# A change to a kernel

A Trainium2 kernel in raw Bass. Each change is traced through the code before it is run; then its result is given, and at the end why.

## The inputs

The reference program's inputs, by name, type and shape:

~~~text
x: float32 [8, 2048, 64]
adj: int32 [2048, 2048]
L0_gnn_W: float32 [64, 64]
L0_gnn_a: float32 [128, 2048]
L1_gnn_Wh: float32 [4, 64, 64]
L1_gnn_bh: float32 [4, 64]
L1_gnn_Wo: float32 [64, 256]
L1_gnn_bo: float32 [64]
L1_gnn_gamma: float32 [64]
L1_gnn_beta: float32 [64]
L2_gnn_weight: float32 [64, 64]
L2_gnn_a: float32 [128, 1]
L3_gnn_W: float32 [64, 64]
L3_gnn_a: float32 [128]
~~~

## The kernel

This version passes the check below. Parts that the changes do not touch are left out, as marked.

~~~python
import concourse.bass as bass
from concourse import mybir
from contextlib import ExitStack
F32 = mybir.dt.float32
F32R = mybir.dt.float32r
BF16 = mybir.dt.bfloat16
I32 = mybir.dt.int32
ALU = mybir.AluOpType
ACT = mybir.ActivationFunctionType
X_AXIS = mybir.AxisListType.X
B, N, D = 8, 2048, 64
P = 128
NB = N // P
H = 4
BANK = 512
NC = N // BANK
HALF = N // 2
MASKED = -1.0e30
EMPTY = -1.0e29
EPS = 1e-5
SIDE_AT = 2
UNITS = 7
GAT2, ADD1, ADD2 = H, H + 1, H + 2
SLOPES = {ADD1: 0.01, ADD2: 0.2}
CH = NB // NC
RING = 3
PROJ = {GAT2: 0, 0: 1, 1: 0, 2: 1, 3: 0}
class Row:
    def __init__(self, unit, t, hn, k):
        self.unit, self.t, self.hn, self.k = unit, t, hn, k
        self.gat = unit <= GAT2
class Segment:
    def __init__(self, units, gap, carried, ahead, tasks):
# ... lines 34 to 37 left out
        if ahead:
            units = units + [(GAT2, 2)]
        for n, (unit, hn) in enumerate(units):
            if n and (gap == "all" or (gap == "last" and n == len(units) - 1)):
                self.rows += [None] * 3
            self.starts.append(len(self.rows))
            for t in range(NB if k < self.blocks else 2):
                row = Row(unit, t, hn, k)
                row.slot = 1 if k == self.blocks - 1 and k % RING == 0 else (k % self.blocks) % RING
                row.nth = n_gat if row.gat else n_add
                row.copier, row.count = [], []
                for q in range(NC):
                    by_dve = not row.gat and q % 2 == 1
                    row.copier.append("dve" if by_dve else "act")
                    row.count.append(dve_tiles if by_dve else act_tiles)
                    dve_tiles, act_tiles = dve_tiles + by_dve, act_tiles + (not by_dve)
                self.rows.append(row)
                n_gat, n_add, k = n_gat + row.gat, n_add + (not row.gat), k + 1
        blocks = [r for r in self.rows if r]
        for row in blocks:
            before = [r.k for r in blocks[:row.k] if r.slot == row.slot]
            row.slot_user = before[-1] if before else row.k - RING
            row.before = blocks[row.k - 1] if row.k else None
        own = [r for r in blocks if r.k < self.blocks]
        self.gats = sum(r.gat for r in own)
        self.adds = len(own) - self.gats
        self.act_tiles = sum(r.copier.count("act") for r in own)
        self.dve_tiles = sum(r.copier.count("dve") for r in own)
        self.steps = range(self.first, len(self.rows) + (0 if ahead else 2))
        for step, name, unit, c in tasks:
            self.tasks.setdefault(step, []).append((name, unit, c))
        assert all(k in ("before", "after") or k in self.steps for k in self.tasks), self.tasks.keys()
    def row(self, step):
        return self.rows[step] if 0 <= step < len(self.rows) else None
    def tally(self, *names):
        return sum(name in names for tasks in self.tasks.values() for name, _, _ in tasks)
def prologue():
    tasks = [("before", name, 0, c) for name in ("xn",) for c in range(NC)]
    tasks += [("before", name, 0, c) for c in range(NC) for name in ("proj", "hn")]
    for u in range(H - 1):
        for c in range(NC):
            tasks += [(NB * u + 2 + 3 * c, "proj", u + 1, c), (NB * u + 3 + 3 * c, "hn", u + 1, c)]
    tasks += [(NB * H + 2, name, GAT2, c) for c in range(NC) for name in ("z0", "z1", "proj", "hn")]
    return Segment([(0, 1), (1, 2), (2, 1), (3, 2)], "last", False, True, tasks)
def main_loop():
    tasks = []
    a1, h1, h2, h3, a2 = (NB * n for n in range(2, 7))
    for c in range(NC):
        n = CH * c
        tasks += [(2 + 3 * c, "xn", 0, c), (3 + 3 * c, "proj", 0, c), (4 + 3 * c, "hn", 0, c)]
        tasks += [(6 + n, "lna", GAT2, c), (9 + n, "lnb", GAT2, c), (11 + n, "lnc", GAT2, c)]
        tasks += [(14 + n, "xt", ADD1, c), (15 + n, "h", ADD1, c), (16 + n, "r", ADD1, c)]
        p1, n1 = ((17, 21), (25, 29), (30, 31), (a1 + 1, a1 + 3))[c]
        tasks += [(p1, "proj", 1, c), (n1, "hn", 1, c)]
        tasks += [(h1 + 2 + 2 * c, "ra", ADD1, c), (h1 + 5 + 2 * c, "rb", ADD1, c)]
        tasks += [(h1 + 2 * c, "proj", 2, c), (h1 + 1 + 2 * c, "hn", 2, c)]
        tasks += [(h1 + 8 + 3 * c, "xt", ADD2, c), (h1 + 9 + 3 * c, "h", ADD2, c), (h1 + 10 + 3 * c, "r", ADD2, c)]
        tasks += [(h2 + 4 + 2 * c, "proj", 3, c), (h2 + 5 + 2 * c, "hn", 3, c)]
        z = (h3 + 7, h3 + 11, a2 + 5, a2 + 9)[c]
        tasks += [(z, "z0", GAT2, c), (z + 1, "z1", GAT2, c)]
        m = (a2 + 1, a2 + 3, a2 + 7, a2 + 11)[c]
        tasks += [(m, "proj", GAT2, c), (m + 1, "hn", GAT2, c)]
        tasks += [(h3 + 4 + n, "close", h3 + n + 3, c), (a2 + 3 + n, "open", a2 + n + 3, c)]
        ra, rb = (a2 + 6 + n, a2 + 8 + n) if c < NC - 1 else ("after", "after")
        tasks += [(ra, "ra", ADD2, c), (rb, "rb", ADD2, c)]
    return Segment([(GAT2, 2), (0, 1), (ADD1, 0), (1, 2), (2, 1), (3, 2), (ADD2, 0)], None, True, True, tasks)
def epilogue():
    tasks = []
    a1, a2 = NB + 3, 2 * (NB + 3)
    for c in range(NC):
        n = CH * c
        tasks += [(min(n + 6 + m, a1 - 1), name, GAT2, c) for m, name in enumerate(("lna", "lnb", "lnc"))]
        tasks += [(min(n + 9 + m, a1 - 1), name, ADD1, c) for m, name in enumerate(("xt", "h", "r"))]
        tasks += [(min(a1 + n + 6 + m, a2 - 1), name, ADD1, c) for m, name in enumerate(("ra", "rb"))]
        tasks += [(min(a1 + n + 8 + m, a2 - 1), name, ADD2, c) for m, name in enumerate(("xt", "h"))]
        tasks += [(a2 - 1, "r", ADD2, c), (a1 + n + 3, "close", NB + n + 3, c)]
        ra, rb = (a2 + 6 + n, a2 + 7 + n) if c < NC - 1 else ("after", "after")
        tasks += [(ra, "ra", ADD2, c), (rb, "rb", ADD2, c)]
    return Segment([(GAT2, 2), (ADD1, 0), (ADD2, 1)], "all", True, False, tasks)
PROLOGUE, LOOP, EPILOGUE = prologue(), main_loop(), epilogue()
class Count:
    def __init__(self, sem, each):
        self.sem, self.each, self.n, self.batch = sem, each, 0, None
    def value(self, n=None):
        n = self.n if n is None else n
        return n if self.batch is None else self.batch * self.each + n
def enter_loop(counts, b):
    for c in counts:
        c.batch, c.start = b, c.n
def leave_loop(counts):
    for c in counts:
        assert c.n - c.start == c.each, (c.sem, c.n - c.start, c.each)
        c.batch, c.n = None, c.start + (B - 1) * c.each
def run_segments(eng, counts, run):
    run(PROLOGUE)
    with eng.Fori(0, B - 1) as b:
        enter_loop(counts, b)
        run(LOOP)
        leave_loop(counts)
    run(EPILOGUE)
def drain_link(eng):
    eng.drain()
def stand_alone_wait(eng, sem, value, gates):
    eng.wait_ge(sem, value)
    eng.sem_inc(gates, 1)
def norm_start(nc, dve, x, sq, sums, var, groups, var_ready):
    drain_link(dve)
    nc.vector.tensor_reduce(sums, x, axis=X_AXIS, op=ALU.add)
    drain_link(dve)
    nc.vector.scalar_tensor_tensor(out=x, in0=spread(sums, groups), scalar=-1.0 / D, in1=x,
                                   op0=ALU.mult, op1=ALU.add)
    drain_link(dve)
    nc.vector.tensor_tensor(sq, x, x, ALU.mult)
    drain_link(dve)
    nc.vector.tensor_reduce(var, sq, axis=X_AXIS, op=ALU.add)
    drain_link(dve)
    nc.vector.tensor_scalar(var, var, 1.0 / D, EPS, ALU.mult, ALU.add).then_inc(var_ready, 1)
def spread(v, groups):
    return v.unsqueeze(2).to_broadcast([P, groups, D])
def gated_sum_layer(nc, x, xt, adj, w, at, x1, mask, ident, half_power, diag, out_sem):
    BD = B * D
    PAIRS = B // 2
    JOUTER = 4
    ACCS = 5
    ctx = ExitStack()
    with ctx:
        def sb(name, shape, dt):
            return ctx.enter_context(nc.sbuf_tensor(name, shape, dt))
        def ps(name):
            return ctx.enter_context(nc.psum_tensor(name, [P, BANK], F32))
        def sem(name):
            return ctx.enter_context(nc.semaphore(name))
        xtp = sb("xtp", [P, PAIRS, N + 1], F32)
        w2 = sb("w2", [P, P], F32)
        hn = sb("hn", [P, NB, BD], F32)
        parts = sb("parts", [P, 3, NB, BD], BF16)
        rest = sb("rest", [P, 2, BD], F32)
# ... lines 175 to 211 left out
        def _(sp):
            sp.wait_ge(cleared, 2)
            sp.dma_start(w2[0:D, 0:D], w).then_inc(w_in, 16)
            sp.dma_start(w2[D:P, D:P], w).then_inc(w_in, 16)
            for pair in range(PAIRS):
                sp.dma_start(xtp[:, pair, 2:], xt[pair, :, 1:]).then_inc(xt_in, 16)
            for k in range(NB):
                for half in range(2):
                    if k >= 1:
                        sp.wait_ge(adj_used, 2 * k + half - 1)
                    sp.dma_start(adjb[:, half, :], adj[k * P:(k + 1) * P, half * HALF:(half + 1) * HALF])\
                      .then_inc(adj_in[half], 16)
        @block.gpsimd
        def _(pool):
# ... lines 226 to 233 left out
            for k in range(NB):
                pool.wait_ge(var_ready, k + 1)
                nc.gpsimd.tensor_tensor(st[:, 2, :], st[:, 1, :], half_power[:, 0:B],
                                        ALU.pow).then_inc(pow_done, 1)
        @block.tensor
        def _(pe):
            pe.wait_ge(w_in, 32)
            pe.wait_ge(xt_in, 16 * PAIRS)
            pe.wait_ge(id_ready, 4)
            for k in range(NB):
                if k >= 1:
                    pe.wait_ge(hn_copied, k)
                for pair in range(PAIRS):
                    last = nc.tensor.matmul(ph[:, pair * P:(pair + 1) * P],
                                            xtp[:, pair, 1 + k * P:1 + (k + 1) * P], w2[:],
                                            start=True, stop=True)
# ... lines 250 to 252 left out
                for pair in range(PAIRS):
                    last = nc.tensor.matmul(pshift[:, pair * P:(pair + 1) * P],
                                            xtp[:, pair, k * P:(k + 1) * P], w2[:],
                                            start=True, stop=True)
                last.then_inc(hs_ready, 1)
                pe.wait_ge(hn_copied, k + 1)
                last = nc.tensor.matmul(psum[:], ones[:], hn[:, k, :], start=(k == 0), stop=(k == NB - 1))
            last.then_inc(sum_ready, 1)
            for j in range(NB):
                pe.wait_ge(adj_used, 2 * j + 2)
                pe.wait_ge(parts_ready, j + 1)
                for i in range(JOUTER):
                    for part in range(3):
                        last = nc.tensor.matmul(acc[i][:], mask[:, j, i * P:(i + 1) * P],
                                                parts[:, part, j, :], start=(j == 0 and part == 0),
                                                stop=(j == NB - 1 and part == 2))
                    if j == NB - 1:
                        last.then_inc(acc_ready, 1)
            for i in range(JOUTER, NB):
                if i >= ACCS:
                    pe.wait_ge(acc_read, i - ACCS + 1)
                for j in range(NB):
                    for part in range(3):
                        last = nc.tensor.matmul(acc[i % ACCS][:], mask[:, j, i * P:(i + 1) * P],
                                                parts[:, part, j, :], start=(j == 0 and part == 0),
                                                stop=(j == NB - 1 and part == 2))
                last.then_inc(acc_ready, 1)
        @block.scalar
        def _(act):
# ... lines 282 to 284 left out
            for k in range(NB):
                act.wait_ge(h_ready, k + 1)
                nc.scalar.copy(hn[:, k, :], ph[:]).then_inc(hn_copied, 1)
                act.wait_ge(hs_ready, k + 1)
                nc.scalar.copy(parts[:, 0, k, :], pshift[:]).then_inc(part1, 1)
# ... lines 290 to 304 left out
        def _(dve):
            for k in range(NB):
                for half in range(2):
                    dve.wait_ge(adj_in[half], 16 * (k + 1))
                    nc.vector.tensor_scalar(mask[:, k, half * HALF:(half + 1) * HALF], adjb[:, half, :], 0,
                                            None, ALU.is_gt).then_inc(adj_used, 1)
                dve.wait_ge(part1, k + 1)
                r = rest[:, k % 2, :]
# ... lines 313 to 319 left out
            for i in range(NB):
# ... lines 321 to 330 left out
                nc.vector.tensor_tensor(t2[:].rearrange("p (b d) -> p b d", b=B),
                                        acc[i % ACCS][:].rearrange("p (b d) -> p b d", b=B), a2,
                                        ALU.mult).then_inc(acc_read, 1)
                drain_link(dve)
                nc.vector.tensor_tensor(t, t, t2[:], ALU.add)
# ... lines 336 to 349 left out
                dve.wait_ge(pow_done, i + 1)
                nc.vector.tensor_tensor(t3, t3, spread(st[:, 2, :], B), ALU.mult).then_inc(x1_ready, 1)
            for k in range(NB):
                nc.vector.tensor_scalar(mask[:, k, :], mask[:, k, :], -1.0, -MASKED, ALU.add, ALU.mult)
# ... lines 354 to 358 left out
def diagonal_blocks(mask):
    return bass.AP(mask[:].tensor, 0, [[NB * N, P], [N + P, NB], [1, P]])
def attention_layers(nc, x1, out, whd, bh, wod, bo, gamma, beta, w2, a2, w3, a3,
                     mask, ident, half_power, diag):
    ctx = ExitStack()
    with ctx:
        def sb(name, shape, dt):
            return ctx.enter_context(nc.sbuf_tensor(name, shape, dt))
        def sem(name):
            return ctx.enter_context(nc.semaphore(name))
# ... lines 369 to 379 left out
        hn = [sb(f"hn{i}", [P, NB, D], F32) for i in range(3)]
        rows = sb("rows", [P, RING, N], F32)
        sr = sb("sr", [P, N], F32)
        pt = sb("pt", [P, 2, N], F32)
        nm = sb("nm", [P, NB, 2], F32)
        rs = sb("rs", [P, NB], F32)
        rc = sb("rc", [P, NB], F32)
# ... lines 387 to 400 left out
        pss = ctx.enter_context(nc.psum_tensor("pss", [P, N], F32))
        tp = [ctx.enter_context(nc.psum_tensor(f"tp{i}", [P, BANK], F32)) for i in range(2)]
        po = ctx.enter_context(nc.psum_tensor("po", [P, BANK], F32))
        px = ctx.enter_context(nc.psum_tensor("px", [P, BANK], F32))
# ... lines 405 to 436 left out
        pv_ready = sem("pv_ready")
        out_read = sem("out_read")
# ... lines 439 to 441 left out
        CONSTS = 10
        ROWS = LOOP.blocks
        TASKS = LOOP.tally
        @block.sync
        def _(sp):
# ... lines 447 to 463 left out
            with sp.Fori(0, B - 1) as b:
                stand_alone_wait(sp, xn_psum, b * NC + 2 * NC, gates)
                sp.dma_start(xin[:], x1[bass.ds(b + 2, 1)].rearrange("o (k p) d -> p (o k) d", p=P))\
                  .then_inc(xin_in, 16)
                dst = out[bass.ds(b, 1)].rearrange("o (k p) d -> p (o k) d", p=P)
                for c in range(NC):
                    blocks = slice(c * CH, (c + 1) * CH)
                    stand_alone_wait(sp, x_done, b * NC + c + 1, gates)
                    sp.dma_start(dst[:, blocks, :], xb[:, blocks, :]).then_inc(x_out, 16)
                stand_alone_wait(sp, x_out, b * (16 * NC) + 16 * NC, gates)
                sp.dma_start(xb[:], x1[bass.ds(b + 1, 1)].rearrange("o (k p) d -> p (o k) d", p=P))\
                  .then_inc(xb_in, 16)
            dst = out[B - 1].rearrange("(k p) d -> p k d", p=P)
            for c in range(NC):
                blocks = slice(c * CH, (c + 1) * CH)
                sp.wait_ge(x_done, (B - 1) * NC + c + 1)
                sp.dma_start(dst[:, blocks, :], xb[:, blocks, :]).then_inc(x_out, 16)
            sp.wait_ge(x_out, B * 16 * NC)
            sp.wait_ge(xin_in, 16 * (B + 1))
        @block.gpsimd
        def _(pool):
# ... lines 485 to 490 left out
            counts = (norms, sr_c, tr_c, read_c, mr_c, diag_c)
            def wait(count, n=None):
                stand_alone_wait(pool, count.sem, count.value(n), gates)
            def run_task(segment, name, unit, c):
                blocks = slice(c * CH, (c + 1) * CH)
                if name in ("lna", "lnb", "ra"):
                    norms.n += 1
                    wait(norms)
                    nc.gpsimd.tensor_tensor(st[:, 2, blocks], st[:, 1, blocks], half_power[:, 0:CH], ALU.pow)\
                      .then_inc(pow_done, 1)
                elif name == "r":
                    sr_c.n += 1
                elif name in ("close", "open"):
                    last = [r for r in segment.rows if r and r.k == unit][0]
                    if last.gat:
                        wait(read_c, read_c.n + 2 * last.k + 2)
                    else:
                        wait(mr_c, mr_c.n + last.nth + 1)
                    view = diagonal_blocks(mask)[:, blocks, :]
                    nc.gpsimd.tensor_tensor(view, view, diag[:, blocks, :],
                                            ALU.add if name == "close" else ALU.subtract).then_inc(diag_set, 1)
                    diag_c.n += 1
            def mask_row(row):
                if row.t == 0:
                    wait(sr_c)
                if row.unit == ADD2 and row.t % CH == 0:
                    wait(diag_c)
                wait(tr_c, tr_c.n + NC * (row.slot_user + 1))
                nc.gpsimd.tensor_tensor(rows[:, row.slot, :], sr[:], mask[:, row.t, :], ALU.add)\
                  .then_inc(mr_ready, 1)
            def run_segment(segment):
                for task in segment.tasks.get("before", ()):
                    run_task(segment, *task)
                for s in segment.steps:
                    row = segment.row(s + 1)
                    if row and not row.gat and row.t > 0:
                        mask_row(row)
                    for task in segment.tasks.get(s, ()):
                        run_task(segment, *task)
                    if row and not row.gat and row.t == 0:
                        mask_row(row)
                for task in segment.tasks.get("after", ()):
# ... lines 533 to 538 left out
            run_segments(pool, counts, run_segment)
        @block.tensor
        def _(pe):
            xin_c = Count(xin_in, 16)
# ... lines 543 to 547 left out
            h2_c = Count(h2_ready, TASKS("proj"))
            hn_c = Count(hn_ready, TASKS("hn", "h"))
            lr_c = Count(lr_ready, TASKS("h"))
            sr_c = Count(sr_ready, TASKS("r"))
            read_c = Count(scores_read, ROWS * 2)
            exp_c = Count(exp_ready, ROWS)
            copied = {"act": Count(pt_act, LOOP.act_tiles), "dve": Count(pt_dve, LOOP.dve_tiles)}
            out_c = Count(out_read, ROWS)
            counts = (xin_c, xr_c, xn_c, xt_c, z_c, zt_c, h2_c, hn_c, lr_c, sr_c, read_c, exp_c, copied["act"],
                      copied["dve"], out_c)
            px_reader = [None]
            def wait(count, n=None):
                stand_alone_wait(pe, count.sem, count.value(n), gates)
            def wait_copy(row, q):
                count = copied[row.copier[q]]
                wait(count, count.n + row.count[q] + 1)
            def px_free():
                if px_reader[0] is not None:
                    wait(px_reader[0])
            def px_used(count):
                count.n += 1
                px_reader[0] = count
            def run_task(name, unit, c):
                cols = slice(c * BANK, (c + 1) * BANK)
                if name == "xn":
# ... lines 573 to 576 left out
                    for q in range(CH):
                        last = nc.tensor.transpose(px[0:D, q * P:(q + 1) * P], xin[:, c * CH + q, :], ident[:])
                    last.then_inc(xn_psum, 1)
                    px_used(xn_c)
                elif name == "xt":
# ... lines 582 to 584 left out
                    for q in range(CH):
                        last = nc.tensor.transpose(px[0:D, q * P:(q + 1) * P], xb[:, c * CH + q, :], ident[:])
                    last.then_inc(xt_psum, 1)
                    px_used(xt_c)
                elif name in ("z0", "z1"):
# ... lines 590 to 594 left out
                    for q in range(CH):
                        last = nc.tensor.transpose(px[:, q * P:(q + 1) * P],
                                                   z[:, c * CH + q, k * P:(k + 1) * P], ident[:])
                    last.then_inc(zt_psum, 1)
                    px_used(zt_c)
                elif name == "proj":
                    px_free()
                    if unit == GAT2:
                        wait(zt_c)
                        for k in range(2):
                            last = nc.tensor.matmul(px[:], wo[:, k, :], zt[:, c % 2, k, :],
                                                    start=(k == 0), stop=(k == 1))
                    else:
                        wait(xn_c)
                        last = nc.tensor.matmul(px[:], wh[:, unit, :], xt[:, cols], start=True, stop=True)
                    last.then_inc(proj_psum, 1)
                    px_used(h2_c)
                elif name == "hn":
                    px_free()
                    for q in range(CH):
                        last = nc.tensor.transpose(px[:, q * D:(q + 1) * D], hf[:, q * P:(q + 1) * P],
                                                   ident[D:P, D:P])
                    last.then_inc(hn_psum, 1)
                    px_used(hn_c)
                elif name == "h":
                    px_free()
                    wait(xt_c)
                    for q in range(CH):
                        last = nc.tensor.matmul(px[:, q * (D + 2):(q + 1) * (D + 2)], xc[:, q * P:(q + 1) * P],
                                                wl[:, unit - ADD1, :], start=True, stop=True)
                    last.then_inc(hn_psum, 1)
                    px_used(lr_c)
                    hn_c.n += 1
                elif name == "r":
                    px_free()
                    wait(lr_c)
                    for q in range(CH):
                        k = c * CH + q
                        last = nc.tensor.transpose(px[:, q * P:(q + 1) * P],
                                                   rt[:, k:k + 1].to_broadcast([P, P]), ident[:])
                    last.then_inc(right_psum, 1)
                    px_used(sr_c)
            def dot_products(row):
                i, rows_t = PROJ[row.unit], slice(row.t * P, (row.t + 1) * P)
                if row.t == 0:
                    wait(h2_c)
                for half in range(2):
                    if row.k:
                        wait(read_c, read_c.n + 2 * (row.k - 1) + half + 1)
                    for c in range(half * NC // 2, (half + 1) * NC // 2):
                        cols = slice(c * BANK, (c + 1) * BANK)
                        moving = ha[i][:, cols]
                        nc.tensor.matmul(pss[:, cols], ha[i][:, rows_t], moving, start=True, stop=False)
                        last = nc.tensor.matmul(pss[:, cols], hb[i][:, rows_t], moving, start=False, stop=True)
                    last.then_inc(scores_ready, 1)
            def run_segment(segment):
                for task in segment.tasks.get("before", ()):
                    run_task(*task)
                for s in segment.steps:
                    row, turned, summed = (segment.row(s - n) for n in range(3))
                    if row and row.gat:
                        dot_products(row)
                    if row and row.t == 0:
                        wait(hn_c)
                    for q in range(NC):
                        if q == (0 if row and not row.gat else SIDE_AT):
                            for task in segment.tasks.get(s, ()):
                                run_task(*task)
                        if turned:
                            if q == 0:
                                wait(exp_c, exp_c.n + turned.k + 1)
                            if q >= 2:
                                wait_copy(turned, q - 2)
                            elif turned.k:
                                wait_copy(turned.before, q + 2)
                            for r in range(CH):
                                jb = CH * q + r
                                last = nc.tensor.transpose(tp[q % 2][:, r * P:(r + 1) * P],
                                                           rows[:, turned.slot, jb * P:(jb + 1) * P], ident[:])
                            last.then_inc(tr_ready, 1)
                        if summed:
                            if q == 0:
                                wait_copy(summed, NC - 2)
                                wait_copy(summed, NC - 1)
                                if summed.k or out_c.n:
                                    wait(out_c, out_c.n + summed.k)
                            for jb in range(CH * q, CH * (q + 1)):
                                last = nc.tensor.matmul(po[:, 0:D], pt[:, summed.k % 2, jb * P:(jb + 1) * P],
                                                        hn[summed.hn][:, jb, :], start=(jb == 0),
                                                        stop=(jb == NB - 1))
                            if q == NC - 1:
                                last.then_inc(pv_ready, 1)
                for task in segment.tasks.get("after", ()):
                    run_task(*task)
                exp_c.n += segment.blocks
                out_c.n += segment.blocks
                read_c.n += 2 * segment.blocks
                copied["act"].n += segment.act_tiles
                copied["dve"].n += segment.dve_tiles
            pe.wait_ge(const_in, 16 * CONSTS)
            pe.wait_ge(slopes_set, 1)
            run_segments(pe, counts, run_segment)
        @block.scalar
        def _(act):
            xn_c = Count(xn_psum, TASKS("xn"))
            xt_c = Count(xt_psum, TASKS("xt"))
            zt_c = Count(zt_psum, TASKS("z0", "z1"))
            proj_c = Count(proj_psum, TASKS("proj"))
            hn_c = Count(hn_psum, TASKS("hn", "h"))
            right_c = Count(right_psum, TASKS("r"))
            sr_c = Count(sr_ready, TASKS("r"))
            lr_c = Count(lr_ready, TASKS("h"))
            read_c = Count(scores_read, ROWS * 2)
            tr_c = Count(tr_ready, ROWS * NC)
            pv_c = Count(pv_ready, ROWS)
            counts = (xn_c, xt_c, zt_c, proj_c, hn_c, right_c, sr_c, lr_c, read_c, tr_c, pv_c)
            def wait(count, n=None):
                stand_alone_wait(act, count.sem, count.value(n), gates)
            def next_of(count):
                count.n += 1
                wait(count)
            def run_task(name, unit, c):
                cols = slice(c * BANK, (c + 1) * BANK)
                blocks = slice(c * CH, (c + 1) * CH)
                if name == "xn":
                    next_of(xn_c)
                    nc.scalar.copy(xt[:, cols], px[0:D, :]).then_inc(xn_ready, 1)
                elif name == "xt":
                    next_of(xt_c)
                    nc.scalar.copy(xc[:], px[0:D, :]).then_inc(xt_ready, 1)
                elif name in ("z0", "z1"):
                    next_of(zt_c)
                    nc.scalar.copy(zt[:, c % 2, int(name[1]), :], px[:]).then_inc(zt_ready, 1)
                elif name == "proj":
                    i = PROJ[unit]
                    next_of(proj_c)
                    nc.scalar.copy(ha[i][0:D, cols], px[0:D, :])
                    nc.scalar.copy(hb[i][D:P, cols], px[D:P, :])
                    nc.scalar.copy(hf, px[D:P, :]).then_inc(h1_ready, 1)
                elif name == "hn":
                    next_of(hn_c)
                    nc.scalar.copy(hn[hn_of(unit)][:, blocks, :],
                                   px[:, 0:CH * D].rearrange("p (k d) -> p k d", d=D)).then_inc(hn_ready, 1)
                elif name == "h":
                    next_of(hn_c)
                    lr_c.n += 1
                    nc.scalar.copy(hn[hn_of(unit)][:, blocks, :],
                                   px[:, 0:CH * (D + 2)].rearrange("p (k d) -> p k d", d=D + 2)[:, :, 0:D])\
                      .then_inc(hn_ready, 1)
                elif name == "r":
                    next_of(right_c)
                    sr_c.n += 1
                    nc.scalar.mul(sr[:, cols], px[:], SLOPES[unit]).then_inc(sr_ready, 1)
            where = [None]
            def hn_of(unit):
                return [r.hn for r in where[0].rows if r and r.unit == unit][0]
            def copy_tile(row, q):
                if not row or row.copier[q] != "act":
                    return
                if q == 0 and (row.k >= 2 or pv_c.n):
                    wait(pv_c, pv_c.n + row.k - 1)
                wait(tr_c, tr_c.n + NC * row.k + q + 1)
                nc.scalar.copy(pt[:, row.k % 2, q * BANK:(q + 1) * BANK], tp[q % 2][:]).then_inc(pt_act, 1)
            def lift_row(row):
                slope = SLOPES[row.unit]
                if row.t == 0:
                    wait(lr_c)
                    wait(sr_c)
                for half in range(2):
                    cols = slice(half * HALF, (half + 1) * HALF)
                    wait(read_c, read_c.n + 2 * (row.k - 1) + half + 1)
                    nc.scalar.activation(pss[:, cols], sr[:, cols], ACT.Relu, scale=(1.0 - slope) / slope,
                                         bias=ls[:, row.unit - ADD1, row.t:row.t + 1]).then_inc(lift_ready, 1)
            def run_segment(segment):
                where[0] = segment
                for task in segment.tasks.get("before", ()):
                    run_task(*task)
                for s in segment.steps:
                    row, turned, following = segment.row(s), segment.row(s - 1), segment.row(s + 1)
                    additive = any(r and not r.gat for r in (row, following))
                    copy_tile(turned, 0)
                    copy_tile(turned, 1)
                    if additive:
                        for task in segment.tasks.get(s, ()):
                            run_task(*task)
                    if following and not following.gat:
                        lift_row(following)
                    if row:
                        wait(read_c, read_c.n + 2 * row.k + 2)
                        nc.scalar.activation(rows[:, row.slot, :], rows[:, row.slot, :], ACT.Exp, scale=-1.0,
                                             bias=nm[:, row.t, 1:2], accum_out=rs[:, row.t:row.t + 1])\
                          .then_inc(exp_ready, 1)
                    if not additive:
                        for task in segment.tasks.get(s, ()):
                            run_task(*task)
                    copy_tile(turned, 2)
                    copy_tile(turned, 3)
                for task in segment.tasks.get("after", ()):
                    run_task(*task)
                read_c.n += 2 * segment.blocks
                tr_c.n += NC * segment.blocks
                pv_c.n += segment.blocks
            run_segments(act, counts, run_segment)
        @block.vector
        def _(dve):
            h1_c = Count(h1_ready, TASKS("proj"))
            hn_c = Count(hn_ready, TASKS("hn", "h"))
            xb_c = Count(xb_in, 16)
            pow_c = Count(pow_done, TASKS("lna", "lnb", "ra"))
            diag_c = Count(diag_set, TASKS("open", "close"))
            scores_c = Count(scores_ready, LOOP.gats * 2)
            lift_c = Count(lift_ready, LOOP.adds * 2)
            mr_c = Count(mr_ready, LOOP.adds)
            tr_c = Count(tr_ready, ROWS * NC)
            pv_c = Count(pv_ready, ROWS)
            counts = (h1_c, hn_c, xb_c, pow_c, diag_c, scores_c, lift_c, mr_c, tr_c, pv_c)
            def wait(count, n=None):
                stand_alone_wait(dve, count.sem, count.value(n), gates)
            def next_of(count):
                count.n += 1
                wait(count)
            def each(v):
                return v[:].unsqueeze(1).to_broadcast([P, CH, D])
            def run_task(name, unit, c):
                cols = slice(c * BANK, (c + 1) * BANK)
                blocks = slice(c * CH, (c + 1) * CH)
                yc, xbc, sq = y[:, blocks, :], xb[:, blocks, :], tmp[:]
                sums, var, rstd = (st[:, n, blocks] for n in range(3))
                if name == "proj":
                    i = PROJ[unit]
                    next_of(h1_c)
                    nc.vector.tensor_tensor(ha[i][D:P, cols], px[D:P, :], hb[i][D:P, cols].bitcast(F32),
                                            ALU.subtract)
                    nc.vector.tensor_tensor(hb[i][0:D, cols], px[0:D, :], ha[i][0:D, cols].bitcast(F32),
                                            ALU.subtract).then_inc(h2_ready, 1)
                elif name == "hn":
                    hn_c.n += 1
                elif name == "h":
                    next_of(hn_c)
                    pair = px[:, 0:CH * (D + 2)].rearrange("p (k d) -> p k d", d=D + 2)
                    nc.vector.tensor_scalar(ls[:, unit - ADD1, blocks].unsqueeze(2), pair[:, :, D:D + 1],
                                            1.0 - SLOPES[unit], None, ALU.mult)
                    nc.vector.tensor_copy(rt[:, blocks].unsqueeze(2), pair[:, :, D + 1:D + 2])\
                      .then_inc(lr_ready, 1)
                elif name == "lna":
                    drain_link(dve)
                    nc.vector.scalar_tensor_tensor(out=yc, in0=yc, scalar=0.2, in1=yc, op0=ALU.mult,
                                                   op1=ALU.max)
                    norm_start(nc, dve, yc, sq, sums, var, CH, var_ready)
                elif name == "lnb":
                    next_of(pow_c)
                    nc.vector.tensor_tensor(yc, yc, spread(rstd, CH), ALU.mult)
                    drain_link(dve)
                    nc.vector.tensor_tensor(yc, yc, each(gam), ALU.mult)
                    drain_link(dve)
                    nc.vector.tensor_tensor(yc, yc, each(bet), ALU.add)
                    if c == 0:
                        xb_c.n += 16
                        wait(xb_c)
                    drain_link(dve)
                    nc.vector.tensor_tensor(xbc, xbc, yc, ALU.add)
                    norm_start(nc, dve, xbc, sq, sums, var, CH, var_ready)
                elif name in ("lnc", "rb"):
                    next_of(pow_c)
                    drain_link(dve)
                    nc.vector.tensor_tensor(xbc, xbc, spread(rstd, CH), ALU.mult)\
                      .then_inc(x_done if unit == ADD2 else x_ready, 1)
                elif name == "ra":
                    drain_link(dve)
                    nc.vector.tensor_tensor(xbc, xbc, yc, ALU.add)
                    norm_start(nc, dve, xbc, sq, sums, var, CH, var_ready)
            def masked_scores(row):
                if row.gat:
                    if row.slot_user >= 0 or tr_c.n:
                        wait(tr_c, tr_c.n + NC * (row.slot_user + 1))
                else:
                    wait(mr_c, mr_c.n + row.nth + 1)
                for half in range(2):
                    cols = slice(half * HALF, (half + 1) * HALF)
                    scores = rows[:, row.slot, cols]
                    count = scores_c if row.gat else lift_c
                    wait(count, count.n + 2 * row.nth + half + 1)
                    nc.vector.tensor_tensor_reduce(
                        out=scores, in0=pss[:, cols], in1=mask[:, row.t, cols] if row.gat else scores,
                        scale=-1.0, scalar=(-2 * MASKED if half == 0 else nm[:, row.t, 0:1]),
                        op0=ALU.add, op1=ALU.min, accum_out=nm[:, row.t, half:half + 1]).then_inc(scores_read, 1)
                    if half == 0:
                        drain_link(dve)
            def copy_tile(row, q):
                if not row or row.copier[q] != "dve":
                    return
                if q == 1:
                    wait(pv_c, pv_c.n + row.k - 1)
                wait(tr_c, tr_c.n + NC * row.k + q + 1)
                nc.vector.tensor_copy(pt[:, row.k % 2, q * BANK:(q + 1) * BANK], tp[q % 2][:]).then_inc(pt_dve, 1)
            def divide(row):
                t, unit = row.t, row.unit
                wait(pv_c, pv_c.n + row.k + 1)
                nc.vector.reciprocal(rc[:, t:t + 1], rs[:, t:t + 1])
                drain_link(dve)
                if row.gat:
                    dst, bias = (z[:, t, unit * D:(unit + 1) * D], bhs[:, unit, :]) if unit < H else \
                                (y[:, t, :], bos[:])
                    nc.vector.scalar_tensor_tensor(out=dst, in0=po[:, 0:D], scalar=rc[:, t:t + 1], in1=bias,
                                                   op0=ALU.mult, op1=ALU.add).then_inc(out_read, 1)
                else:
                    nc.vector.tensor_scalar(y[:, t, :], po[:, 0:D], rc[:, t:t + 1], None, ALU.mult)\
                      .then_inc(out_read, 1)
                if unit < H and t % CH == CH - 1:
                    part = z[:, t + 1 - CH:t + 1, unit * D:(unit + 1) * D]
                    drain_link(dve)
                    nc.vector.scalar_tensor_tensor(out=part, in0=part, scalar=0.2, in1=part, op0=ALU.mult,
                                                   op1=ALU.max).then_inc(z_ready, 1)
            def run_segment(segment):
                for task in segment.tasks.get("before", ()):
                    run_task(*task)
                for s in segment.steps:
                    row, turned, summed = (segment.row(s - n) for n in range(3))
                    if row:
                        if row.unit == GAT2 and row.t == 0 and segment is LOOP:
                            wait(diag_c, diag_c.n + TASKS("close") + 1)
                        if row.unit == GAT2 and row.t == CH:
                            wait(diag_c, diag_c.n)
                        masked_scores(row)
                    copy_tile(turned, 1)
                    for task in segment.tasks.get(s, ()):
                        run_task(*task)
                    copy_tile(turned, 3)
                    if summed:
                        divide(summed)
                for task in segment.tasks.get("after", ()):
                    run_task(*task)
                tr_c.n += NC * segment.blocks
                pv_c.n += segment.blocks
                scores_c.n += 2 * segment.gats
                lift_c.n += 2 * segment.adds
                mr_c.n += segment.adds
                diag_c.n += segment.tally("open", "close")
                drain_link(dve)
            dve.wait_ge(const_in, 16 * CONSTS)
            for k in range(2):
                for side in range(2):
                    drain_link(dve)
                    nc.vector.tensor_tensor(wa, wl[:, k:k + 1, 0:D], av[:, 2 * k + side:2 * k + side + 1, :],
                                            ALU.mult)
                    drain_link(dve)
                    last = nc.vector.tensor_reduce(wl[:, k, D + side:D + side + 1], wa, axis=X_AXIS, op=ALU.add)
            last.then_inc(slopes_set, 1)
            diag_c.n += TASKS("open", "close")
            run_segments(dve, counts, run_segment)
def build(nc, x, xt, adj, w0, a0, whd, bh, wod, bo, gamma, beta, w2, a2, w3, a3, out):
    x1 = nc.dram_tensor("x1", [B + 1, N, D], F32).ap()
    with ExitStack() as ctx:
        mask = ctx.enter_context(nc.sbuf_tensor("mask", [P, NB, N], BF16))
        diag = ctx.enter_context(nc.sbuf_tensor("diag", [P, NB, P], BF16))
        ident = ctx.enter_context(nc.sbuf_tensor("ident", [P, P], F32))
        half_power = ctx.enter_context(nc.sbuf_tensor("half_power", [P, NB], F32))
        gated_sum_layer(nc, x, xt, adj, w0, a0, x1, mask, ident, half_power, diag, None)
        attention_layers(nc, x1, out, whd, bh, wod, bo, gamma, beta, w2, a2, w3, a3,
                         mask, ident, half_power, diag)
def kernel(x, adj, L0_gnn_W, L0_gnn_a, L1_gnn_Wh, L1_gnn_bh, L1_gnn_Wo, L1_gnn_bo, L1_gnn_gamma,
# ... lines 956 to 959 left out
    def c(v):
        return np.ascontiguousarray(v)
# ... lines 962 to 982 left out
    args = [nc.dram_tensor(f"in_{n}", a.shape, mybir.dt.from_np(a.dtype), kind="ExternalInput").ap()
            for n, a in arrays.items()]
    out = nc.dram_tensor("out_0", [B, N, D], F32, kind="ExternalOutput").ap()
# ... lines 986 to 989 left out
~~~

## The check

Each version is built for the chip and then run in the instruction-level simulator with its race detector on. The run must end, and the outputs must be finite and agree with the reference within bounds. A version can fail by a data race, a semaphore race, a deadlock, NaN or inf, wrong values, a read of memory that it has not written, or a refusal by the build. The simulator fills memory that was never written with NaN and refuses most reads of bytes that still belong to an earlier tile. The race detector takes semaphore waits and drains, with what follows from them, as order. Queue order serves between TensorE's matmuls and transposes, except in the row-tile case below; on another engine it does not order a compute instruction's write after an earlier compute instruction's read, whatever the distance. It also counts as data races, when nothing orders them, two engines on one PSUM bank and 32-partition quadrant, reads included; two matmuls from different row tiles of one tiling mode into one bank and quadrant; and two Pool instructions in which different Q7 cores both read or both write the same 16 partitions, the cores being counted from each operand's start partition. A wait on an engine's compute instruction covers its earlier compute instructions. Most reads of SBUF or PSUM bytes last written under another tensor's name are refused, padding included.

## Change 1, to the kernel above

~~~diff
--- before.py
+++ after.py
@@ -87,7 +87,7 @@
         tasks += [(2 + 3 * c, "xn", 0, c), (3 + 3 * c, "proj", 0, c), (4 + 3 * c, "hn", 0, c)]
         tasks += [(6 + n, "lna", GAT2, c), (9 + n, "lnb", GAT2, c), (11 + n, "lnc", GAT2, c)]
         tasks += [(14 + n, "xt", ADD1, c), (15 + n, "h", ADD1, c), (16 + n, "r", ADD1, c)]
-        p1, n1 = ((17, 21), (25, 29), (30, 31), (a1 + 1, a1 + 3))[c]
+        p1, n1 = ((17, 21), (25, 29), (a1 + 1, a1 + 3), (a1 + 5, a1 + 7))[c]
         tasks += [(p1, "proj", 1, c), (n1, "hn", 1, c)]
         tasks += [(h1 + 2 + 2 * c, "ra", ADD1, c), (h1 + 5 + 2 * c, "rb", ADD1, c)]
         tasks += [(h1 + 2 * c, "proj", 2, c), (h1 + 1 + 2 * c, "hn", 2, c)]
@@ -673,13 +673,14 @@
                                                            rows[:, turned.slot, jb * P:(jb + 1) * P], ident[:])
                             last.then_inc(tr_ready, 1)
                         if summed:
+                            sums = po[:, summed.k % 2 * D:(summed.k % 2 + 1) * D]
                             if q == 0:
                                 wait_copy(summed, NC - 2)
                                 wait_copy(summed, NC - 1)
-                                if summed.k or out_c.n:
-                                    wait(out_c, out_c.n + summed.k)
+                                if summed.k >= 2 or out_c.n:
+                                    wait(out_c, out_c.n + summed.k - 1)
                             for jb in range(CH * q, CH * (q + 1)):
-                                last = nc.tensor.matmul(po[:, 0:D], pt[:, summed.k % 2, jb * P:(jb + 1) * P],
+                                last = nc.tensor.matmul(sums, pt[:, summed.k % 2, jb * P:(jb + 1) * P],
                                                         hn[summed.hn][:, jb, :], start=(jb == 0),
                                                         stop=(jb == NB - 1))
                             if q == NC - 1:
@@ -771,14 +772,14 @@
                     run_task(*task)
                 for s in segment.steps:
                     row, turned, following = segment.row(s), segment.row(s - 1), segment.row(s + 1)
-                    additive = any(r and not r.gat for r in (row, following))
+                    additive = row and not row.gat
                     copy_tile(turned, 0)
                     copy_tile(turned, 1)
                     if additive:
                         for task in segment.tasks.get(s, ()):
                             run_task(*task)
-                    if following and not following.gat:
-                        lift_row(following)
+                        if following and not following.gat:
+                            lift_row(following)
                     if row:
                         wait(read_c, read_c.n + 2 * row.k + 2)
                         nc.scalar.activation(rows[:, row.slot, :], rows[:, row.slot, :], ACT.Exp, scale=-1.0,
@@ -789,6 +790,8 @@
                             run_task(*task)
                     copy_tile(turned, 2)
                     copy_tile(turned, 3)
+                    if not additive and following and not following.gat:
+                        lift_row(following)
                 for task in segment.tasks.get("after", ()):
                     run_task(*task)
                 read_c.n += 2 * segment.blocks
@@ -889,16 +892,17 @@
                 nc.vector.tensor_copy(pt[:, row.k % 2, q * BANK:(q + 1) * BANK], tp[q % 2][:]).then_inc(pt_dve, 1)
             def divide(row):
                 t, unit = row.t, row.unit
+                sums = po[:, row.k % 2 * D:(row.k % 2 + 1) * D]
                 wait(pv_c, pv_c.n + row.k + 1)
                 nc.vector.reciprocal(rc[:, t:t + 1], rs[:, t:t + 1])
                 drain_link(dve)
                 if row.gat:
                     dst, bias = (z[:, t, unit * D:(unit + 1) * D], bhs[:, unit, :]) if unit < H else \
                                 (y[:, t, :], bos[:])
-                    nc.vector.scalar_tensor_tensor(out=dst, in0=po[:, 0:D], scalar=rc[:, t:t + 1], in1=bias,
+                    nc.vector.scalar_tensor_tensor(out=dst, in0=sums, scalar=rc[:, t:t + 1], in1=bias,
                                                    op0=ALU.mult, op1=ALU.add).then_inc(out_read, 1)
                 else:
-                    nc.vector.tensor_scalar(y[:, t, :], po[:, 0:D], rc[:, t:t + 1], None, ALU.mult)\
+                    nc.vector.tensor_scalar(y[:, t, :], sums, rc[:, t:t + 1], None, ALU.mult)\
                       .then_inc(out_read, 1)
                 if unit < H and t % CH == CH - 1:
                     part = z[:, t + 1 - CH:t + 1, unit * D:(unit + 1) * D]
@@ -909,8 +913,8 @@
                 for task in segment.tasks.get("before", ()):
                     run_task(*task)
                 for s in segment.steps:
-                    row, turned, summed = (segment.row(s - n) for n in range(3))
-                    if row:
+                    following, row, turned, summed = (segment.row(s - n) for n in range(-1, 3))
+                    if row and row.gat:
                         if row.unit == GAT2 and row.t == 0 and segment is LOOP:
                             wait(diag_c, diag_c.n + TASKS("close") + 1)
                         if row.unit == GAT2 and row.t == CH:
@@ -920,6 +924,8 @@
                     for task in segment.tasks.get(s, ()):
                         run_task(*task)
                     copy_tile(turned, 3)
+                    if following and not following.gat:
+                        masked_scores(following)
                     if summed:
                         divide(summed)
                 for task in segment.tasks.get("after", ()):
~~~

### Trace

1. Hunks in order.
- H1: in `main_loop`, the unit-1 `proj`/`hn` tasks for c=2 move from steps 30/31 to 33/35, and for c=3 from 33/35 to 37/39 (`a1` = 32). Touches `px`, `hf`, `ha[1]`, `hb[1]`, `hn[2]`.
- H2: TensorE writes its PV sums to `po[:, 0:64]` or `po[:, 64:128]` by `summed.k % 2`. The wait on `out_read` drops from `out_c.n + summed.k` to `out_c.n + summed.k - 1`, and its guard becomes `summed.k >= 2 or out_c.n`.
- H3, H4: on ScalarE, `additive` now depends on `row` only. `lift_row(following)` runs before the Exp when `row` is additive, otherwise after `copy_tile(turned, 3)`. Touches `pss`, `sr`, `lift_ready`, `scores_read`.
- H5: VectorE `divide` reads the same half of `po` by `row.k % 2`.
- H6, H7: VectorE runs `masked_scores` for additive rows one step early, before `divide(summed)`. Touches `rows`, `pss`, `nm`, `mr_ready`, `lift_ready`.

2. The layout of `po`. It is declared `nc.psum_tensor("po", [P, BANK], F32)`: 512 fp32 per partition, 2048 bytes. The Trainium skill, page "PSUM — Partial Sum Buffer", gives a bank as 2 KiB per partition. `pss` takes 4 banks, `tp` 2, `po` 1 and `px` 1, which fills all 8. Columns 0:64 (bytes 0 to 255) and 64:128 (bytes 256 to 511) therefore share one bank, on all 128 partitions. Both slices are in bounds and are legal as matmul outputs and VectorE inputs.

3. H2 and H5 through the prologue. Part of `Segment.__init__` is left out (`self.first`, `self.blocks`, initial counters). The prologue has units 0 to 3 with k = 0..63, and `gap="last"` puts no gap between them, so row k sits at step k. All of them are gat rows. `out_c.n` starts at 0.
- TensorE sums row k at step k+2. VectorE divides row k at its step k+2, after `wait(pv_c, pv_c.n + row.k + 1)`, and increments `out_read` on the instruction that reads `po`. So `out_read` = k+1 means that the divide of row k is done.
- k=0: TensorE writes columns 0:64 with no wait, and `pv_ready` becomes 1. VectorE then reads columns 0:64.
- k=1 (step 3): the old code waited for `out_read` >= 1. In the new code the guard `1 >= 2 or 0` is false, so there is no wait. TensorE writes columns 64:128.
- k=2: the wait is `out_read` >= 1, the divide of row 0. The divide of row 1 is not covered by it.
- k=30: the wait is >= 29, the divide of row 28. The same pattern holds to k=63.
The bytes being overwritten are protected, since row k-2 used the same half. The bank is the open question.

4. Does another wait place TensorE's matmuls for row 1 after VectorE's read for row 0? TensorE at step 3 has row=3, turned=2, summed=1. Its waits before the first `matmul(sums, ...)` are:
- `dot_products(3)`: `wait(read_c, read_c.n + 2*2 + half + 1)`, values 5 and 6. These are the two reduces of `masked_scores(row 2)`, at VectorE step 2. In that step the order is `masked_scores(row)`, copies, tasks, `divide(summed)` for row 0. The wait covers earlier VectorE instructions, and the divide of row 0 comes later.
- `wait(exp_c, exp_c.n + 3)`: ScalarE's Exp of row 2, which waited on `scores_read` >= 6, the same point.
- `wait_copy(turned.before, 2)`, `wait_copy(summed, 2)` and `wait_copy(summed, 3)`: for gat rows the copier is "act". These are the copies of row 1, issued at ScalarE step 2 after that Exp. `copy_tile` waits on `tr_ready` and `pv_ready`, both from TensorE, and neither followed `out_read` at that point.
- Tasks run at `q == SIDE_AT` = 2, after the q=0 and q=1 matmuls. The prologue has `proj` at step 2 and `hn` at step 3. At step 3, `px_free()` waits on `h2_ready`, from VectorE's `proj` task at step 2, which also precedes `divide`.
No chain from `out_read` = 1 reaches those matmuls. TensorE's write of `po[:, 64:128]` and VectorE's `scalar_tensor_tensor(... in0=sums ...)` reading `po[:, 0:64]` are two engines on one bank and all four quadrants, with no order between them. The same skill page states that a different address in the same bank and quadrant still collides, and that guards must go by bank and quadrant. The check counts this pair as a data race. It arises at the second summed row of the prologue and repeats on every gat row after it.

5. Written-bits in `po`. `start=(jb == 0)` clears the bits of the whole bank but leaves the data. The groups for k and k+1 are issued one after the other on TensorE, and matmuls complete in program order, so no group is open when the next `start` arrives. The values in the other half stay readable and the sums are right.

6. Semaphore values of the new wait. In later segments `out_c.n` is nonzero, and the target `out_c.n + summed.k - 1` is one below the old target. `out_read` has a single incrementing engine, VectorE, in queue order, so each value names one instruction. A lower target cannot block.

7. H3, H4, H6, H7 in the prologue. Every row is gat, including the two ahead rows of GAT2 (`unit <= GAT2`). `additive` is false or None, `lift_row` never runs, and VectorE's `if row and row.gat` takes the old path. Nothing changes before the fault of step 4.

8. H6/H7 in the loop. The units are GAT2 k 0..15, unit 0 k 16..31, ADD1 k 32..47. At VectorE step 31, `masked_scores(32)` waits on `mr_ready` and `lift_ready`.
- ScalarE's `lift_row(32)` now comes at the end of step 31. It waits on `lr_c`, `sr_c` and `scores_read` for row 31, which VectorE produced at the start of its step 31.
- The last `r` task for ADD1 is at 16+12 = 28, so `sr` is complete.
- GpSimd's `mask_row(32)` waits on `tr_ready` for `slot_user`, about row 29, transposed at TensorE step 30.
- TensorE step 31 needs `out_read` for row 27 only, so VectorE holding `divide(29)` behind `masked_scores(32)` does not close a cycle here. With the old wait it needed row 28, also done at step 30.
- Middle row, step 40: `lift_row(41)` waits on scores of row 40, produced at VectorE step 39. `mask_row(41)` needs the transposes of row 38 at TensorE step 39, whose waits point to step 38 and earlier.
No cycle appears at these steps, and the increments per segment are unchanged for the asserts in `leave_loop`.

9. H1. Unit 1 starts at step 48, so its `proj`/`hn` at 33/35/37/39 finish first. `ha[1]` was last read by unit 0's `dot_products` up to step 31. The c=0 and c=1 tasks already sit at 17 and 25, so those columns overlap unit 0's range; `PROJ[0]` = 1 and `PROJ[1]` = 0, so unit 1 writes `ha[0]`, last read by GAT2 up to step 15. This corrects the H1 line of step 1: the buffers are `ha[0]` and `hb[0]`. `hn[2]` was read by GAT2's sums up to step 17, well before 35. Each `proj` still precedes its `hn` with no other `proj` in between, so `hf` is consistent. All four steps lie inside `self.steps`.

10. Weighing. The build should accept the change, since no allocation or operand kind is new. The first attention fault is the unordered pair in `po`, met at prologue step 3 on every schedule because no wait chain exists for it. The reordered additive path runs only later, in the loop and the epilogue, and shows no deadlock in the traced steps. The forecast is a data race reported as a PSUM bank conflict between TensorE's PV matmul and VectorE's `divide`.

Verdict before the run: it fails with a data race (chance of passing: 4 in 100).

### Result

The version failed with a data race.

~~~text
PsumBankConflict: PSUM bank conflict (core 0): DVE READ(po) and the earlier PE WRITE(po) both use PSUM bank 6, partitions 0-31, and nothing orders them: the earlier instruction is PE instruction #1037 and engine DVE is only synchronized with PE instructions through #1021.
Prior Instruction I-2777 :  PE Matmult out=[dt.float32@po_set+64:[[512, 128], [1, 64]]] in=[dt.float32@hn1_set+192:[[1024, 128], [1, 64]], dt.float32@pt_set+2432:[[4096, 128], [1, 128]]] start_tensor_calc=False stop_tensor_calc=False tile_size=(128, 128) tile_position=(0, 0) 
Current Instruction I-23739 : DVE TensorScalarPtr out=[dt.float32@z_set:[[4096, 128], [1, 64]]] in=[dt.float32@po_set:[[512, 128], [1, 64]], dt.float32@rc_set:[[16, 128], [1, 1]], dt.float32@bhs_set:[[256, 128], [1, 64]]] op0=AluOpType.mult reverse0=False op1=AluOpType.add reverse1=False apply_transpose=False is_tensor_scalar_addr=False is_scalar_tensor_tensor=True is_tensor_tensor_scan=False negate_second_output=False  update:S[out_read]++1
~~~

## Trying a fix

Step 4 already found this: the message's DVE read of `po` columns 0:64 and PE write at `po_set+64` share bank 6. The lowered `out_read` target permits both. A repair must wait for the previous row's divide; all eight banks are taken, so separate banks are unavailable.

~~~diff
--- before.py
+++ after.py
@@ -678,6 +678,6 @@
                                 wait_copy(summed, NC - 2)
                                 wait_copy(summed, NC - 1)
-                                if summed.k >= 2 or out_c.n:
-                                    wait(out_c, out_c.n + summed.k - 1)
+                                if summed.k or out_c.n:
+                                    wait(out_c, out_c.n + summed.k)
                             for jb in range(CH * q, CH * (q + 1)):
                                 last = nc.tensor.matmul(sums, pt[:, summed.k % 2, jb * P:(jb + 1) * P],
~~~

Each PV group now follows the preceding `divide`, whose own wait already follows its matmuls, so `po` is ordered both ways. The risk is a cycle with the early `masked_scores`: at VectorE step s it needs TensorE only through step s, whose sums need the divide of row s-3, finished at step s-1. Even block 111, reusing row 109's slot, fits. The moved lifts and tasks could still hide another race, but none was found. Chance of passing: 88 in 100.

The patched version passed the check.

The run confirms that the restored wait ends the race and that the early `masked_scores` causes no deadlock with it; the patched version was not run on a chip. The patch cures the fault. The alternating halves stay but lose their purpose, the overlap of one row's sums with the previous row's `divide`. "The lowered `out_read` target permits both" is false for the reported pair: row 1 had no wait, through the guard `summed.k >= 2 or out_c.n`. The remark on block 111 rests on `self.blocks`, which is set in left-out lines.

## Why change 1 failed

Two engines must not use one PSUM bank and quadrant without an order between them, whatever the columns: the check counts it, and the Trainium skill, page "PSUM — Partial Sum Buffer", agrees. Before the change, `wait(out_c, out_c.n + summed.k)` kept the two apart. On a chip the run would go wrong whenever the two accesses overlap in time: that page reports a `PSUM_COLLISION` error and mostly wrong data for the reader.

The trace in hindsight. Step 4 decided it, on step 2's bank count.

False statements:
- Step 1: "`ha[1]`, `hb[1]`"; `PROJ[1]` = 0, as step 9 corrected.
- Step 4: "repeats on every gat row after it"; the first GAT2 row after the three-step gap is ordered, since `dot_products(65)` waits on scores that VectorE issues at step 67, after `divide` of row 63 at step 65.
- Step 8: "waits point to step 38 and earlier"; the q=2 and q=3 transposes wait on row 38's copies, issued at step 39.

Step 3 rested on left-out `__init__` lines; the message bears it out. The trace named no second fault, and the run of the patched version showed none.

To carry over. When a change double-buffers a matmul output and relaxes the wait on its reader, check that the two buffers lie in different PSUM banks or quadrants. A write to one column half of a 2 KiB bank still needs an order, by a wait or a chain of waits, after another engine's latest read of the other half in the same quadrant.
